# A change to a kernel

A Trainium2 kernel in Tile for eight cores. Each change is traced through the code before it is run; then its result is given, and at the end why.

## The inputs

From the reference program:

~~~python
kernel_name = 'mk_decoder_postln_d1_seqx_r8_92580d'
~~~

The reference program's inputs, by name, type and shape, before any split over the cores:

~~~text
x: bfloat16 [32, 56, 128]
ctx_1024: bfloat16 [32, 1500, 128]
L0_attn_w_qkv: bfloat16 [128, 384]
L0_attn_proj_matrix: bfloat16 [16, 8, 32]
L0_attn_w_out: bfloat16 [128, 128]
L0_attn_b_out: bfloat16 [128]
L0_xattn_Wq: bfloat16 [128, 128]
L0_xattn_bq: bfloat16 [128]
L0_xattn_Wk: bfloat16 [128, 128]
L0_xattn_bk: bfloat16 [128]
L0_xattn_Wv: bfloat16 [128, 128]
L0_xattn_bv: bfloat16 [128]
L0_xattn_Wo: bfloat16 [128, 128]
L0_xattn_bo: bfloat16 [128]
L0_ffn_W1: bfloat16 [128, 512]
L0_ffn_b1: bfloat16 [512]
L0_ffn_quantum_phases: bfloat16 [512]
L0_ffn_quantum_weights_real: bfloat16 [512]
L0_ffn_quantum_weights_imag: bfloat16 [512]
L0_ffn_W2: bfloat16 [512, 128]
L0_ffn_b2: bfloat16 [128]
~~~

## The kernel

This version passes the check below. Parts that the changes do not touch are left out, as marked.

~~~python
import contextlib
import numpy as np
import ml_dtypes
import concourse.bass as bass
from concourse import mybir
BF = mybir.dt.bfloat16
F32 = mybir.dt.float32
ACT = mybir.ActivationFunctionType
ALU = mybir.AluOpType
ENG = mybir.EngineType
NQ = 56
NB = 4
KC = 125
NC = 12
TP = 2
EPS = 1e-5
MAGIC = 12582912.0
TWO_PI = float(2.0 * np.pi)
ROOT = float(np.sqrt(128.0))
SCALE = float(1.0 / np.sqrt(8.0))
def input_shard_spec():
    core = ("core_a", "core_b", "hbm")
    return {"x": (core, None, None), "ctx_1024": (core, None, None)}
def _constants():
    p = np.arange(128)[:, None]
    kvmask = (p // 32 == (np.arange(32)[None] // 8)).astype(np.float32)
    pmask = (p // 8 == np.arange(16)[None]).astype(np.float32)
    hmask = (p % 64 // 8 == np.arange(8)[None]).astype(np.float32)
    eps = np.float32(1e-8)
    parts = []
    for _ in range(3):
        h = np.float32(ml_dtypes.bfloat16(eps))
        parts.append(h)
        eps = np.float32(eps - h)
    zep = np.zeros((128, 32))
    zep[0:3] = np.array(parts)[:, None]
    root = np.float32(np.sqrt(128 * EPS))
    sep = np.zeros((128, 1))
    sep[0] = np.float32(ml_dtypes.bfloat16(root))
    sep[1] = root - sep[0]
    return np.concatenate([kvmask, pmask, zep, hmask, sep], 1).astype(ml_dtypes.bfloat16)
def _selections():
    m = np.arange(64)
    sel = np.zeros((128, 4, 64))
    for s in range(2):
        mine = m[m // 8 % 2 == s]
        sel[32 * (mine // 16) + mine % 16, s, mine] = 1
        sel[32 * (mine // 16) + 16 + mine % 16, 2 + s, mine] = 1
    return sel.reshape(128, 256).astype(ml_dtypes.bfloat16)
def kernel(tc, ins, outs):
    nc = tc.nc
    out = outs[0]
    x, ctx = ins["x"], ins["ctx_1024"]
    ca = nc.inline_tensor(_constants(), name="masks")
    cb = nc.inline_tensor(_selections(), name="selections")
    with contextlib.ExitStack() as es:
        one = es.enter_context(tc.tile_pool(name="one", bufs=1))
        wk = es.enter_context(tc.tile_pool(name="wk", bufs=3))
        pp = es.enter_context(tc.tile_pool(name="pp", bufs=5))
        ps_o = es.enter_context(tc.tile_pool(name="ps_o", bufs=1, space=bass.MemoryType.PSUM))
        ps_m = es.enter_context(tc.tile_pool(name="ps_m", bufs=3, space=bass.MemoryType.PSUM))
        head = es.enter_context(contextlib.ExitStack())
        ps_h = head.enter_context(tc.tile_pool(name="ps_h", bufs=4, space=bass.MemoryType.PSUM))
        es.enter_context(tc.manual_schedule(engines={ENG.PE, ENG.Activation, ENG.DVE, ENG.Pool, ENG.SP}))
        tiles = []
        def mtile(shape, dtype, tag, name):
            tiles.append(name)
            return ps_m.tile(shape, dtype, tag=tag, name=name)
        def mm(o, l, r, start=True, stop=True, **kw):
            return nc.tensor.matmul(o, l, r, start=start, stop=stop, skip_group_check=True, **kw)
        def mmc(o, l, r, start=True, stop=True):
            m = l.shape[-1]
            for j in range(0, m, 32):
                e = min(j + 32, m)
                mm(o[j:e], l[:, j:e], r, start, stop)
        def vcopy(o, i):
            return nc.vector.tensor_copy(out=o, in_=i)
        def acopy(o, i):
            return nc.scalar.copy(out=o, in_=i)
        def flat(t):
            return t.rearrange("p a b -> p (a b)")
        ident = one.tile([128, 128], BF, name="ident")
# ... lines 83 to 85 left out
        xt = one.tile([128, 2, 128], BF, name="xt")
        nc.vector.memset(xt[:], 0.0)
        xv = x.rearrange("(a b) n d -> b n a d", b=2)
        csa = one.tile([128, 89], BF, name="csa")
        kvmask, pmask, zep, hmask = csa[:, 0:32], csa[:, 32:48], csa[:, 48:80], csa[:, 80:88]
        sep = csa[:, 88:89]
        wqkv = one.tile([128, 384], BF, name="wqkv")
        proj = one.tile([128, 32], BF, name="proj")
        wraw = one.tile([128, 4, 128], BF, name="wraw")
        wout = one.tile([128, 128], BF, name="wout")
        w1 = one.tile([128, 512], BF, name="w1")
        w2 = one.tile([128, 4, 128], BF, name="w2")
        rows = one.tile([32, 128], BF, name="rows")
        brow = one.tile([128, 4, 128], BF, name="brow")
        b1row = one.tile([128, 512], BF, name="b1row")
        nc.vector.memset(rows[:], 0.0)
        nc.vector.memset(brow[:], 0.0)
        KEY = [0, 0, 0, 4]
        cT = [one.tile([128, 1504], BF, name=f"cT{b}") for b in range(NB)]
        kT = [one.tile([128, 1500], BF, name=f"kT{b}") for b in range(NB)]
        wT = one.tile([128, 4, 128], BF, name="wT")
        wvT, wqT, woT, wkT = (wT[:, i, :] for i in range(4))
        vv = [one.tile([128, NC, 8, 32], BF, name=f"vv{b}") for b in range(NB)]
        va = [one.tile([128, 4, 64], BF, name=f"va{b}") for b in range(NB)]
        def rows_of(b):
            return slice(64 * (b % 2), 64 * (b % 2) + NQ)
        crows = ctx.rearrange("b k d -> (b k) d")
        def load_ctx(b, lo, hi):
            r = 1500 * b - KEY[b]
            nc.sync.dma_start_transpose(out=cT[b][:, lo:hi], in_=crows[r + lo:r + hi])
        def load_w(e, i, n):
            e.dma_start(out=wraw[:, i, :], in_=ins["L0_xattn_" + n][:, :])
# ... lines 118 to 141 left out
        for b in range(4):
            nc.gpsimd.memset(vv[b][:, :, :, 16:32], 1.0)
        for b in (2, 3):
            nc.gpsimd.memset(va[b][:], 0.0)
            nc.gpsimd.memset(va[b][rows_of(b), :, 32:64], 1.0)
        nc.gpsimd.memset(b1row[:], 0.0)
        yc, dg = one.tile([128, 128], BF, name="yca"), one.tile([128, NQ], BF, name="dga")
        for t in (yc, dg):
            nc.vector.memset(t[:], 0.0)
        mhalf = one.tile([128, 1], F32, name="mhalf")
        nc.vector.memset(mhalf[:], -0.5)
        magic = one.tile([128, 1], F32, name="magic")
        nc.vector.memset(magic[:], MAGIC)
        epsc = one.tile([128, 1], F32, name="epsc")
        nc.vector.memset(epsc[:], EPS)
        ones = one.tile([128, 128], BF, name="ones")
        nc.vector.memset(ones[:], 1.0)
        for b in range(2):
            nc.vector.memset(va[b][:], 0.0)
            nc.vector.memset(va[b][rows_of(b), :, 32:64], 1.0)
        x1b = one.tile([128, 2, 128], BF, name="x1b")
        x2b = one.tile([128, 2, 128], BF, name="x2b")
        x2T = one.tile([128, 2, 128], BF, name="x2T")
        frac = one.tile([128, 2, 4, 128], F32, name="frac")
        ob = one.tile([128, 2, 128], BF, name="ob")
        mine = one.tile([128, 128], BF, name="mine")
        mine2 = one.tile([NQ, 128], BF, name="mine2")
        last = one.tile([NQ, 128], BF, name="last")
        got, got1, got2 = (one.tile([NQ // TP, 8, TP * 128], BF, name=f"got{b}") for b in range(3))
        hello = one.tile([NQ // TP, 8, TP * 2], BF, name="hello")
        gotl = one.tile([NQ // TP, 8, TP * 128], BF, name="gotl")
        nc.vector.memset(x1b[:], 0.0)
        pbd = one.tile([128, 16, 32], BF, name="pbd")
        vecs = one.tile([128, 32], F32, name="vecs")
        hmf = one.tile([128, 8], F32, name="hmf")
        qbd = [one.tile([128, 8, NQ], BF, name=f"qbd{b}") for b in range(NB)]
        hb = one.tile([128, 512], BF, name="hb")
        dgt, dgh = (one.tile([128, NQ], BF, name=n) for n in ("dgt", "dgh"))
        means = one.tile([128, 8], F32, name="means")
        def center(w, k):
            n, m = w.shape[1], means[0:w.shape[0], k:k + w.shape[1]]
            nc.vector.tensor_reduce(out=m, in_=w, axis=mybir.AxisListType.X, op=ALU.add)
            nc.gpsimd.tensor_scalar(out=m, in0=m, scalar1=1.0 / 128, scalar2=None, op0=ALU.mult)
            nc.gpsimd.tensor_tensor(out=w, in0=w, in1=m.unsqueeze(2).broadcast_to([w.shape[0], n, 128]), op=ALU.subtract)
        def root_mean_square(py, sl, name):
            sq = wk.tile([128, 129], BF, tag="sq", name="sq" + name)
            ss = wk.tile([128, 1], F32, tag="ss", name="ss" + name)
            rs = wk.tile([128, 1], F32, tag="rs", name="rs" + name)
            nc.scalar.activation(out=sq[sl], in_=py[sl, 0:129], func=ACT.Square, accum_out=ss[sl])
            nc.gpsimd.tensor_tensor(out=rs[sl], in0=ss[sl], in1=mhalf[sl], op=ALU.pow)
            return ss, rs
        ste = [one.tile([128, 9], F32, name=f"ste{i}") for i in range(4)]
        def rstd_eps(mv, sl):
            rs = wk.tile([128, 1], F32, tag="rs", name="rse")
            nc.gpsimd.tensor_tensor(out=rs[sl], in0=mv[sl, 1:2], in1=mhalf[sl], op=ALU.pow)
            return rs
        def rstd_of(mv, sl, on_act, name):
            rs = wk.tile([128, 1], F32, tag="rs", name="rs" + name)
            if on_act:
                nc.scalar.activation(out=rs[sl], in_=mv[sl, 1:2], func=ACT.Ln, bias=epsc[sl])
                nc.scalar.activation(out=rs[sl], in_=rs[sl], func=ACT.Exp, scale=-0.5)
            else:
                nc.gpsimd.tensor_scalar(out=rs[sl], in0=mv[sl, 1:2], scalar1=EPS, scalar2=None, op0=ALU.add)
                nc.gpsimd.tensor_tensor(out=rs[sl], in0=rs[sl], in1=mhalf[sl], op=ALU.pow)
            return rs
        def stats(r, sl, name):
            st = wk.tile([128, 6], F32, tag="st", name="st" + name)
            mv = wk.tile([128, 2], F32, tag="mv", name="mv" + name)
            nc.vector.bn_stats(out=st[sl], in_=r)
            nc.vector.bn_aggr(out=mv[sl], in_=st[sl])
            return mv
        def normed(o, py, sl, mv, rs):
            return nc.vector.tensor_scalar(out=o, in0=py, scalar1=mv[sl, 0:1], scalar2=rs[sl], op0=ALU.subtract, op1=ALU.mult)
        def transpose(o, i, col):
            k, m = i.shape[0], i.shape[-1]
            idn = ident[0:k, 0:k] if k == 128 or i.base_partition() == 0 else ident[64:64 + k, 64:64 + k]
            if not col:
                return nc.tensor.transpose(o, i, idn)
            for j in range(0, m, 32):
                e = min(j + 32, m)
                nc.tensor.transpose(o[j:e], i[:, j:e], idn)
        qf = [one.tile([128, 4, 128], BF, name=f"qf{a}") for a in range(2)]
        kfs = [None, None]
        def features(a, first):
# ... lines 226 to 230 left out
            xT = wk.tile([128, 128], BF, tag="xT", name="xT")
# ... lines 232 to 238 left out
            kqT = wk.tile([128, 2, 128], BF, tag="kqT", name="kqT")
# ... lines 240 to 245 left out
            ke = wk.tile([128, 512], BF, tag="ke", name="ke")
            kr = wk.tile([128, 512], BF, tag="kr", name="kr")
            qe = wk.tile([128, 4, 128], BF, tag="qe", name="qe")
            if first:
                pk = [ps_h.tile([128, 256], F32, tag="h", name="pk") for i in range(2)]
# ... lines 251 to 278 left out
        def attend(b, first):
# ... lines 280 to 288 left out
            km = wk.tile([128, 8, 32], BF, tag="kvm", name="kvm")
# ... lines 290 to 298 left out
            zr = wk.tile([128, NQ], F32, tag="zr", name="zr")
            nc.vector.reciprocal(out=zr[:], in_=pa[:, 1, :])
            aT = wk.tile([128, NQ], BF, tag="aT", name="aT")
            nc.vector.tensor_tensor(out=aT[:], in0=pa[:, 0, :], in1=zr[:], op=ALU.mult)
            if first:
                py = tile([128, 128], F32, tag=tag, name="py")
# ... lines 305 to 308 left out
                py = tile([128, 128], F32, tag=tag, name="py")
# ... lines 310 to 314 left out
            x1T = wk.tile([128, NQ], BF, tag="x1T", name="x1T")
# ... lines 316 to 348 left out
        def context(b, c):
            return cT[b][:, KEY[b] + KC * c:KEY[b] + KC * c + KC]
        def score(o, b, u, k, q, start=True, stop=True):
            h = slice(64 * u, 64 * u + 64)
            return mm(o, kT[b][h, k], flat(qbd[b][h, q]), start, stop)
        def keys(b, first):
            for g in range(3):
                p = (ps_h.tile if first else mtile)([128, 500], F32, tag="h" if first else "m", name="pk")
                (mm if first else mmc)(p[:], wkT, cT[b][:, KEY[b] + 500 * g:KEY[b] + 500 * g + 500])
                (acopy if first else vcopy)(kT[b][:, 500 * g:500 * g + 500], p[:])
                yield
        def values(b, first):
            for g in range(3):
                p = mtile([128, 4, 128], F32, tag="m", name="pvv")
                for c in range(4):
                    (mm if first else mmc)(p[:KC, c, :], context(b, 4 * g + c), wvT)
                (acopy if first else vcopy)(vv[b][:KC, 4 * g:4 * g + 4, :, 0:16],
                                            p[:KC].rearrange("k c (g d) -> k c g d", d=16))
                yield 270, 600, 0
        turnb = one.tile([128, 4, NQ], F32, name="turnb")
        recs = one.tile([128, 48 + NQ], F32, name="recs")
        nc.gpsimd.memset(recs[:], 1.0)
        cl = one.tile([128, 48 + NQ], F32, name="cl")
        good = one.tile([128, 48 + NQ], BF, name="good")
        def clip(w):
            nc.vector.tensor_scalar(out=cl[:, w], in0=recs[:, w], scalar1=1e25, scalar2=1e-25, op0=ALU.min, op1=ALU.max)
        def compare(w):
            nc.vector.tensor_tensor(out=good[:, w], in0=cl[:, w], in1=recs[:, w], op=ALU.is_equal)
        def after(b, po):
            a, h, sl = b // 2, 64 * (b % 2), rows_of(b)
            oc = wk.tile([128, 4, NQ], BF, tag="oc", name="oc")
# ... lines 380 to 393 left out
            oT = wk.tile([128, NQ], BF, tag="oT", name="oT")
# ... lines 395 to 405 left out
            yield 0, 320, 0
            pt = mtile([128, 128], BF, tag="m", name="ptx")
            transpose(pt[:], x2b[:, a, :], True)
            vcopy(x2T[:, a, sl], pt[:, sl])
            yield 70, 100, 0
            ph = mtile([128, 4, NQ], F32, tag="m", name="ph")
            for c in range(4):
                cs = slice(128 * c, 128 * c + 128)
                m_(ph[:, c, :], w1[:, cs], x2T[:, a, sl], True, True)
            t = wk.tile([128, 4, NQ], F32, tag="t", name="t")
            n = wk.tile([128, 4, NQ], F32, tag="n", name="n")
            e = nc.gpsimd
            nc.vector.scalar_tensor_tensor(out=t[:], in0=ph[:], scalar=0.1 / TWO_PI, in1=turnb[:], op0=ALU.mult, op1=ALU.add)
            e.tensor_scalar(out=n[:], in0=t[:], scalar1=MAGIC, scalar2=MAGIC, op0=ALU.add, op1=ALU.subtract)
            e.tensor_tensor(out=frac[:, a, :, sl], in0=t[:], in1=n[:], op=ALU.subtract)
            if b == 2:
                clip(slice(0, 48))
                compare(slice(0, 48))
            yield 260, 350, 0
        def after_last(b, po):
            a, sl = b // 2, rows_of(b)
            oc = [wk.tile([128, 2, NQ], BF, tag=f"oc{r}", name=f"oc{r}") for r in range(2)]
            pv = po.rearrange("p (r s n) -> p r s n", r=2, s=2)
            vcopy(oc[0][:], pv[:, 0])
            vcopy(oc[1][:], pv[:, 1])
            py = ps_t.tile([128, 129], F32, tag="t", name="pyx")
            pT = mtile([128, NQ], F32, tag="m", name="pyT")
            mm(py[sl, 0:128], ones[:, 0:NQ], brow[:, 1, :], True, False)
            mm(py[sl, 0:128], bvb[:], woT, False, False)
            mm(py[sl, 0:128], ident[:, sl], x1b[:, a, :], False, False)
            mm(py[sl, 128:129], ones[:, 0:NQ], sep, False, True)
            mm(pT[:], brow[:, 1, :], ones[:, 0:NQ], True, False)
            mm(pT[:], woT, bvb[:], False, False)
            mm(pT[:], x1b[:, a, :], ident[:, sl], False, False)
            yield
            pn = mtile([128, 2, NQ], F32, tag="m", name="pn")
            for r in range(2):
                for t in (1, 0):
                    for k in range(2):
                        mm(pn[64 * r:64 * r + 64, t, :], sel[:, 2 * t + k, :], oc[r][:, k, :], t == 1 and k == 0, True)
            rec = recs[:, 48:48 + NQ]
            nc.vector.reciprocal(out=rec, in_=pn[:, 1, :])
            yield
            oT = wk.tile([128, NQ], BF, tag="oT", name="oT")
            nc.vector.tensor_tensor(out=oT[:], in0=pn[:, 0, :], in1=rec, op=ALU.mult)
            yield
            mm(py[sl, 0:128], oT[:], woT, False, True)
            mm(pT[:], woT, oT[:], False, True)
            yT = wk.tile([128, NQ], BF, tag="yT", name="yT")
            vcopy(yT[:], pT[:])
            rs = root_mean_square(py, sl, "x")[1]
            yield
            yc = wk.tile([128, 128], BF, tag="yc", name="yc")
            nc.vector.tensor_scalar(out=yc[sl], in0=py[sl, 0:128], scalar1=ROOT, scalar2=None, op0=ALU.mult)
            yield
            ht = [mtile([128, 256], F32, tag="m", name="ht0"), ps_o.tile([128, 512], F32, tag="o", name="ht1")[:, 0:256]]
            for k in range(2):
                mm(ht[k][sl], yT[:], w1[:, 256 * k:256 * k + 256])
                (vcopy, acopy)[k](hb[sl, 256 * k:256 * k + 256], ht[k][sl])
            yield
            for t, k in ((dgt, ROOT * 0.1 / TWO_PI), (dgh, ROOT)):
                nc.vector.tensor_scalar(out=t[sl], in0=ident[sl, sl], scalar1=rs[sl], scalar2=k, op0=ALU.mult, op1=ALU.mult)
            nc.gpsimd.tensor_scalar(out=x2b[sl, a, :], in0=yc[sl], scalar1=rs[sl], scalar2=None, op0=ALU.mult)
            yield
            ph = [mtile([128, 2, NQ], F32, tag="m", name="ph0"), ps_o.tile([128, 512], F32, tag="o", name="ph1")[:, 0:2 * NQ].rearrange("p (c n) -> p c n", c=2)]
            for k in range(2):
                for i in range(2):
                    mm(ph[k][:], ident[:], turns[:, i, 2 * k:2 * k + 2].unsqueeze(2).broadcast_to([128, 2, NQ]), i == 0, False)
            yield
            for c in range(4):
                mm(ph[c // 2][:, c % 2, :], hb[:, 128 * c:128 * c + 128], dgt[:], False, True)
            yield
            n = [wk.tile([128, 2, NQ], F32, tag=f"n{k}", name=f"n{k}") for k in range(2)]
            nc.vector.tensor_scalar(out=n[0][:], in0=ph[0][:], scalar1=MAGIC, scalar2=None, op0=ALU.add)
            nc.scalar.activation(out=n[1][:], in_=ph[1][:], func=ACT.Identity, bias=magic[:])
            yield
            for k in range(2):
                nc.vector.scalar_tensor_tensor(out=frac[:, a, 2 * k:2 * k + 2, sl], in0=n[k][:], scalar=MAGIC, in1=ph[k][:],
                                               op0=ALU.subtract, op1=ALU.subtract)
            yield
        fl = one.tile([1, 1], mybir.dt.int32, name="fl")
        def count():
            clip(slice(48, 48 + NQ))
            yield
            compare(slice(48, 48 + NQ))
            yield
            pc = mtile([128, 48 + NQ], F32, tag="m", name="pc")
            mm(pc[0:1, :], ones[:, 0:1], good[:])
            yield
            nc.vector.tensor_reduce(out=fl[:], in_=pc[0:1, :], axis=mybir.AxisListType.X, op=ALU.min)
            yield
        pbm = one.tile([128, 896], BF, name="pbm")
        ocm = one.tile([128, 4, NQ], BF, name="ocm")
        mx = one.tile([112, 8, 3], F32, name="mx")
        mxs = one.tile([112, 8], F32, name="mxs")
        mxb = one.tile([112, 16], BF, name="mxb")
        hsel = one.tile([16, 8], BF, name="hsel")
        recm = one.tile([128, 4, 4], F32, name="recm")
        neg = one.tile([16, KC], BF, name="neg")
        bd = one.tile([16, 8, 112], BF, name="bd")
        oTm = one.tile([128, NQ], BF, name="oTm")
        stm = one.tile([128, 6], F32, name="stm")
        mvm = one.tile([128, 2], F32, name="mvm")
        rsm = one.tile([128, 1], F32, name="rsm")
        tm, nm = (one.tile([128, 4, NQ], F32, name=n) for n in ("tm", "nm"))
        def with_max():
            p0, p1, p2 = ps = [ps_t.tile([128, 512], F32, tag="t", name="pmx") for _ in range(3)]
            v, s, p, order = nc.vector, nc.scalar, nc.tensor, tc.alloc_semaphore("order")
            X = mybir.AxisListType.X
# ... lines 515 to 517 left out
            def on(e, *work):
                stages.append((e, work))
            def rowmax(b, h):
                hs = slice(64 * (h // 4), 64 * (h // 4) + 64)
                on(p, *[lambda g=g: mm(ps[g][:112, 0:500], flat(qbd[b][hs, 2 * (h % 4):2 * (h % 4) + 2]),
                                       kT[b][hs, 500 * g:500 * g + 500]) for g in range(3)])
                on(v, *[lambda g=g: v.tensor_reduce(out=mx[:, h, g:g + 1], in_=ps[g][:112, 0:500], axis=X, op=ALU.max)
                        for g in range(3)])
            def chunk_scores(b, c):
                for u in range(2):
                    score(ps[u][:KC, 0:448], b, u, slice(KC * c, KC * c + KC), slice(0, 8), True, False)
                    i = mm(ps[u][:KC, 0:448], neg[:], flat(bd[:, 4 * u:4 * u + 4]), False, True)
                return i
            def chunk(b, c):
                on(p, lambda: chunk_scores(b, c))
                on(s, *[lambda u=u: s.activation(out=pbm[:KC, 448 * u:448 * u + 448], in_=ps[u][:KC, 0:448], func=ACT.Exp, scale=SCALE)
                        for u in range(2)])
                on(p, lambda: products_av(b, c, p2, pbm))
            def row(b):
# ... lines 537 to 565 left out
                on(s, lambda: s.activation(out=rsm[sl], in_=rsm[sl], func=ACT.Exp, scale=-0.5))
                on(v, lambda: normed(x2b[sl, a, :], p0[sl, 0:128], sl, mvm, rsm))
                on(p, lambda: mm(p1[:, 0:NQ], x2b[sl, a, :], ident[sl, sl]))
                on(v, lambda: vcopy(x2T[:, a, sl], p1[:, 0:NQ]))
                ph = p0[:, 0:4 * NQ].rearrange("p (c n) -> p c n", c=4)
                for c in range(4):
                    cs = slice(128 * c, 128 * c + 128)
                    on(p, lambda c=c, cs=cs: mm(ph[:, c, :], w1[:, cs], x2T[:, a, sl], True, True))
                on(v, lambda: v.scalar_tensor_tensor(out=tm[:], in0=ph, scalar=0.1 / TWO_PI, in1=turnb[:], op0=ALU.mult, op1=ALU.add))
                on(v, lambda: v.tensor_scalar(out=nm[:], in0=tm[:], scalar1=MAGIC, scalar2=MAGIC, op0=ALU.add, op1=ALU.subtract))
                on(v, lambda: v.tensor_tensor(out=frac[:, a, :, sl], in0=tm[:], in1=nm[:], op=ALU.subtract))
            on(v, lambda: v.memset(neg[:], -1.0))
            on(v, lambda: v.tensor_tensor(out=hsel[:], in0=ident[0:16, 0:8], in1=ident[0:16, 8:16], op=ALU.add))
            for b in range(NB):
                row(b)
            with tc.tile_critical(name="with_max", done={(order, len(stages)): used}):
                for k, (e, work) in enumerate(stages):
                    if k:
                        e.wait_ge(order, k)
# ... lines 585 to 587 left out
        turn = one.tile([128, 4], F32, name="turn")
        tmp = one.tile([128, 4], F32, name="tmp")
        sc = one.tile([128, 2, 4], F32, name="sc")
        wrs, wis = (one.tile([128, 4], F32, name=n) for n in ("wrs", "wis"))
        turns = one.tile([128, 2, 4], BF, name="turns")
        b1c = one.tile([128, 4], F32, name="b1c")
        sel = one.tile([128, 4, 64], BF, name="sel")
        bvb = one.tile([128, NQ], BF, name="bvb")
        def phases():
            p = nc.gpsimd
            p.tensor_scalar(out=turn[:], in0=vecs[:, 4:8], scalar1=1.0 / TWO_PI, scalar2=None, op0=ALU.mult)
            p.tensor_scalar(out=tmp[:], in0=turn[:], scalar1=MAGIC, scalar2=MAGIC, op0=ALU.add, op1=ALU.subtract)
            p.tensor_tensor(out=sc[:, 0, :], in0=turn[:], in1=tmp[:], op=ALU.subtract)
            p.tensor_scalar(out=sc[:, 1, :], in0=sc[:, 0, :], scalar1=0.25, scalar2=None, op0=ALU.add)
            p.tensor_scalar(out=tmp[:], in0=sc[:, 1, :], scalar1=MAGIC, scalar2=MAGIC, op0=ALU.add, op1=ALU.subtract)
            p.tensor_tensor(out=sc[:, 1, :], in0=sc[:, 1, :], in1=tmp[:], op=ALU.subtract)
            p.tensor_scalar(out=tmp[:], in0=vecs[:, 12:16], scalar1=0.1, scalar2=None, op0=ALU.mult)
            p.tensor_tensor(out=wrs[:], in0=vecs[:, 8:12], in1=tmp[:], op=ALU.mult)
            p.tensor_tensor(out=wis[:], in0=vecs[:, 12:16], in1=tmp[:], op=ALU.mult)
        def biased():
            pb1 = mtile([128, 4], F32, tag="m", name="pb1")
            mmc(pb1[0:32, 0:1], w2[:, 3, 0:32], ones[:, 0:1])
            for c in range(4):
                mmc(pb1[:, c:c + 1], b1row[:, 128 * c:128 * c + 128], ones[:, 0:1])
            vcopy(b1c[:], pb1[:])
            vcopy(bvb[:], vecs[:, 1:2].broadcast_to([128, NQ]))
            p = nc.gpsimd
            p.tensor_scalar(out=b1c[:], in0=b1c[:], scalar1=0.1 / TWO_PI, scalar2=None, op0=ALU.mult)
            p.tensor_tensor(out=turn[:], in0=sc[:, 0, :], in1=b1c[:], op=ALU.add)
            p.tensor_copy(out=turnb[:], in_=turn[:].unsqueeze(2).broadcast_to([128, 4, NQ]))
            p.tensor_copy(out=turns[:, 0, :], in_=turn[:])
            p.tensor_tensor(out=turn[:], in0=turn[:], in1=turns[:, 0, :], op=ALU.subtract)
            p.tensor_copy(out=turns[:, 1, :], in_=turn[:])
            yield
            center(brow[0:1, 1:3, :], 4)
            yield
            center(w2[:, 0:2, :], 0)
            yield
            center(w2[:, 2:4, :], 2)
            yield
            center(wT[:, 2:3, :], 6)
            yield
        def load_vecs():
            pv = mtile([128, 32], BF, tag="m", name="pvec")
            nc.tensor.transpose(pv[:], rows[:], ident[0:32, 0:32])
            vcopy(vecs[:], pv[:])
        junk = ps_o.tile([128, 512], F32, tag="o", name="junk")
        def warm(n):
            for _ in range(n):
                mm(junk[:, 0:64], ones[:], ones[:, 0:64])
        f0, s0, s1 = features(0, True), attend(0, True), attend(1, False)
        v0, k0 = values(0, True), keys(0, True)
# ... lines 640 to 679 left out
        ps_s = main.enter_context(tc.tile_pool(name="ps_s", bufs=2, space=bass.MemoryType.PSUM, reuse_waits="tile"))
        AV_, S_, E_ = 223, 310, 800
        FEATURES = [(70, 150, 0, 1), (200, 750, 0, 2), (260, 0, 0, 1, 478), (270, 800, 0, 1, 478), (0, 820, 0, 0)]
        ATTEND = [(140, 340, 0, 1), (110, 680, 0, 1), (210, 400, 900, 1), (0, 320, 0, 0), (70, 100, 0, 1), (30, 560, 0, 1)]
        KEYS = [(260, 585, 0, 1)] * 3
        VALUES = [(270, 600, 0, 1)] * 3
        AFTER = [(0, 350, 0, 0), (270, 700, 0, 1), (70, 200, 0, 1), (210, 400, 900, 1), (0, 320, 0, 0), (70, 100, 0, 1),
# ... lines 687 to 690 left out
        FAR = 10 ** 9
        def add(g, costs, dls, ready=0):
            side.append({"g": g, "c": list(costs), "d": list(dls), "t": ready, "held": []})
        def begin(e):
            t = max(clock["pe"], e["t"])
            n = e["c"][0][3]
            return max(t, sorted(free)[n - 1]) if n else t
# ... lines 698 to 723 left out
        def step():
            clock["start"] = max(clock["act"], clock["pe"] + 190)
            clock["act"] = clock["start"] + E_
            clock["pe"] += AV_
            while True:
                end = max(clock["act"], clock["start"] + E_) - 190 - S_ + 40
                able = [e for e in side if begin(e) + e["c"][0][0] <= end]
                if not able:
                    break
                part(min(able, key=lambda e: e["d"][0]))
        def scores(prev):
            clock["pe"] = max(clock["pe"], prev + 60) + S_
        def finish(i):
            while True:
                due = [e for e in side if e["d"][0] <= i]
                if not due:
                    break
                part(min(due, key=lambda e: begin(e)))
        def by(last, n, gap=1.0):
            return [last - gap * (n - 1 - i) for i in range(n)]
        def both(f, *more):
            yield from f
            for m in more:
                add(*m, clock["dve"])
        def clears():
            for t in (hb, dgt, dgh):
                nc.vector.memset(t[:], 0.0)
            for t in (ob, x2b):
                nc.vector.memset(t[:], 0.0)
            yield
            for h in (NQ, 64 + NQ):
                nc.vector.memset(x2T[:, :, h:h + 8], 0.0)
                nc.vector.memset(frac[:, :, :, h:h + 8], 0.0)
            yield
            for t in (mine, mine2, last):
                nc.vector.memset(t[:], 0.0)
            for t in ste:
                nc.vector.memset(t[:, 6:8], 0.0)
                nc.vector.memset(t[:, 8:9], 128 * EPS)
            yield
        nc.sync.dma_start(out=b1row[0:1, :], in_=ins["L0_ffn_b1"][None, :])
        nc.sync.dma_start(out=w1[:], in_=ins["L0_ffn_W1"][:, :])
        nc.sync.dma_start(out=w2[:], in_=ins["L0_ffn_W2"].rearrange("(c p) d -> p c d", p=128))
        nc.gpsimd.dma_start(out=flat(sel[:]), in_=cb[:, :])
        add(s1, ATTEND, by(11, 6))
        add(keys(1, False), KEYS, (10, 14, 18))
        add(biased(), [(20, 250, 0, 1)] + [(0, 330, 0, 0)] * 4, (21, 22, 23, 24, 25), 12000)
# ... lines 771 to 779 left out
        def products_av(b, c, po, pt_):
            for r in range(2):
                for j in range(4):
                    g = 4 * r + j
                    i = mm(po[32 * j:32 * j + 32, 112 * r:112 * r + 112], vv[b][:KC, c, g, :], pt_[:KC, 112 * g:112 * g + 112],
                       c == 0 and r == 0, c == NC - 1)
            return i
        def busy():
            mm(cur[0][:, 384:512], ones[:], ones[:], False, True)
        def flush():
            b, c, pt_ = pend.pop(0)
            if c == 0:
                cur[0] = ps_o.tile([128, 512], F32, tag="o", name=f"po{b}")
            po = cur[0][:, 0:224]
            if b == NB - 1 and c == NC - 1:
                for _ in range(6):
                    busy()
# ... lines 797 to 802 left out
        for b in range(NB):
            for c in range(NC):
                finish(12 * b + c)
                s = ps_s.tile([128, 2, 512], F32, tag="s", name="s")
                pb = pp.tile([128, 896], BF, tag="p", name="p")
                for u in range(2):
                    score(s[:KC, u, 0:448], b, u, slice(KC * c, KC * c + KC), slice(0, 8))
                scores(clock["start"])
                nc.scalar.activation(out=pb[:KC].rearrange("p (u k) -> p u k", u=2), in_=s[:KC, :, 0:448],
                                     func=ACT.Exp, scale=SCALE)
                pend.append((b, c, pb))
                if len(pend) > 2:
# ... lines 815 to 819 left out
        main.close()
        cc = es.enter_context(tc.collective(replica_groups=[list(range(8))], shared_outs=[got[:], got1[:], got2[:], gotl[:], hello[:]], sems=5))
        ps_t = es.enter_context(tc.tile_pool(name="ps_t", bufs=4, space=bass.MemoryType.PSUM, reuse_waits="tile"))
        sn = one.tile([128, 2, 4], F32, name="sn")
        av = one.tile([128, 4], F32, name="av")
        dA = one.tile([128, 4, 128], BF, name="dA")
        sb = one.tile([128, 2, 4, 128], BF, name="sb")
        def sines(a, w, c=slice(0, 4), scale=TWO_PI):
            nc.scalar.activation(out=sb[:, a, c, w], in_=frac[:, a, c, w], func=ACT.Sin, scale=scale)
        def ffn(a, w, o, st, tile, tag, parts, fast=False):
            n = w.stop - w.start
            sl = slice(0, n)
            k = 4 // parts
            pz = [ps_t.tile([128, k, n], F32, tag="t", name="pz") for _ in range(parts)]
            for c in range(4):
                cs = slice(128 * c, 128 * c + 128)
                mm(pz[c // k][:, c % k, :], b1row[:, cs], ones[:, 0:n], c % k == 0, False)
                if fast:
                    mm(pz[c // k][:, c % k, :], hb[:, cs], dgh[:], False, False)
                else:
                    mm(pz[c // k][:, c % k, :], w1[:, cs], x2T[:, a, w], False, False)
            yield
            ab = wk.tile([128, 4, 128], BF, tag="ab", name="ab")
            for c in range(4):
                mm(pz[c // k][:, c % k, :], dA[:, c, :], sb[:, a, c, w], False, True)
            for i in range(parts):
                nc.scalar.activation(out=ab[:, k * i:k * i + k, 0:n], in_=pz[i][:], func=ACT.Relu)
            yield
            py = tile([128, 129], F32, tag=tag, name="pyf")
            mm(py[sl, 0:128], ones[:, 0:n], brow[:, 2, :], True, False)
            mm(py[sl, 0:128], ident[w, w], x2b[w, a, :], False, False)
            if fast:
                mm(py[sl, 128:129], ones[:, 0:n], sep, False, True)
            yield
            for c in range(4):
                mm(py[sl, 0:128], ab[:, c, 0:n], w2[:, c, :], False, c == 3)
                if c % 2:
                    yield
            if fast:
                ss, rs = root_mean_square(py, sl, "f")
                yc = wk.tile([128, 128], F32, tag="ycf", name="ycf")
                nc.vector.tensor_scalar(out=yc[sl], in0=py[sl, 0:128], scalar1=ROOT, scalar2=None, op0=ALU.mult)
                yield ss
                nc.vector.tensor_scalar(out=o, in0=yc[sl], scalar1=rs[sl], scalar2=None, op0=ALU.mult)
                yield
                return
            mv = wk.tile([128, 2], F32, tag="mv", name="mve")
            nc.vector.bn_stats(out=st[sl, 0:6], in_=py[sl, 0:128])
            yield
            nc.vector.bn_aggr(out=mv[sl], in_=st[sl])
            rs = rstd_eps(mv, sl)
            yield mv
            normed(o, py[sl, 0:128], sl, mv, rs)
            yield
        def broadcast(k, o, i):
            return cc.remote_dma_broadcast_einops(o, i, remote_sem=cc.sems[k], repeat="R (q t) f -> S q R (t f)", sizes={"t": TP})
        ov = out.rearrange("(r a b) (q t) d -> b a q r (t d)", a=2, b=2, t=TP)
        pace = one.tile([1, 1], F32, name="pace")
        def store(e, b, i):
            e.dma_start(out=ov[b % 2, b // 2], in_=i)
        w0, w2_, w3 = slice(0, 128), slice(0, NQ), slice(64, 64 + NQ)
        halves = [slice(0, 2), slice(2, 4)]
        send = [lambda: broadcast(3, hello[:], ones[0:NQ, 0:2]),
                lambda: [broadcast(0, got[:], mine[rows_of(0)]), broadcast(4, got1[:], mine[rows_of(1)])],
                lambda: broadcast(1, got2[:], mine2[:]), lambda: broadcast(2, gotl[:], last[:])]
        def forwards(tile, tag, fast=False):
            return (ffn(0, w0, mine[:], ste[0], tile, tag, 2), ffn(1, w2_, mine2[:], ste[1], ps_t.tile, "t", 1),
                    ffn(1, w3, last[:], ste[2], tile, tag, 2, fast))
        def amplitude(c):
            if c == 3:
                return nc.vector.tensor_scalar(out=dA[:, c, :], in0=ident[:], scalar1=av[:, c:c + 1], scalar2=None, op0=ALU.mult)
            return nc.scalar.activation(out=dA[:, c, :], in_=ident[:], func=ACT.Copy, scale=av[:, c:c + 1])
        g3, (f0, f2, f3), cn = after_last(3, cur[0][:, 0:224]), forwards(mtile, "m", True), count()
        next(g3)
        nc.scalar.activation(out=sn[:], in_=sc[:], func=ACT.Sin, scale=TWO_PI)
        sines(0, w0)
        sines(1, w2_)
        nc.gpsimd.tensor_tensor(out=av[:], in0=sn[:, 1, :], in1=wrs[:], op=ALU.mult)
        nc.gpsimd.tensor_tensor(out=tmp[:], in0=sn[:, 0, :], in1=wis[:], op=ALU.mult)
        nc.gpsimd.tensor_tensor(out=av[:], in0=av[:], in1=tmp[:], op=ALU.add)
        amplitude(0)
        next(g3)
        next(g3)
        next(f0)
        next(cn)
        next(cn)
        amplitude(3)
        next(g3)
        next(cn)
        next(f2)
        amplitude(1)
        amplitude(2)
        next(cn)
        next(g3)
# ... lines 914 to 919 left out
        with tc.If(rv < 128, preferred_fallthrough_block=False) as bad:
# ... lines 921 to 923 left out
            sines(0, w0)
            sines(1, slice(0, 128))
            incs = [send[0]()]
            for k, g in enumerate(forwards(ps_t.tile, "t")):
                for _ in g:
                    pass
                incs.append(send[k + 1]())
        with bad.Else():
            send[0]()
            next(g3)
            next(f2)
            next(f0)
            next(f3)
            next(f0)
            next(f0)
            next(g3)
            next(f0)
            for c in halves:
                sines(1, w3, c, -TWO_PI)
            for _ in range(4):
                next(f2)
            next(f0)
            next(f2)
            next(f3)
            next(f0)
            send[1]()
            for _ in range(3):
                next(f3)
            ss = next(f3)
            acopy(pace[:], ss[0:1, 0:1])
            next(f2)
            send[2]()
            next(f3)
# ... lines 957 to 960 left out
        cc.wait_inc(cc.sems[4], incs[1][1], acquire=[got1[:]])
        cc.wait_inc(cc.sems[1], incs[2], acquire=[got2[:]])
        store(nc.scalar, 1, got1[:])
        store(nc.scalar, 2, got2[:])
        cc.wait_inc(cc.sems[2], incs[3], acquire=[gotl[:]])
        store(nc.sync, 3, gotl[:])
~~~

## The check

Each version is built for the chip and then run in the instruction-level simulator with its race detector on. The run must end, and the outputs must be finite and agree with the reference within bounds. A version can fail by a data race, a semaphore race, a deadlock, NaN or inf, wrong values, a read of memory that it has not written, or a refusal by the build. The simulator fills memory that was never written with NaN and refuses most reads of bytes that still belong to an earlier tile. Tile gives a tile its slot at its first write; tiles of one tag take their slots in the order in which the code first writes them, while other ready work may be reordered; a deadlock over slots is found when the kernel is built. The race detector takes semaphore waits and drains, with what follows from them, as order. Queue order serves between TensorE's matmuls and transposes, except in the row-tile case below; on another engine it does not order a compute instruction's write after an earlier compute instruction's read, whatever the distance. It also counts as data races, when nothing orders them, two engines on one PSUM bank and 32-partition quadrant, reads included; two matmuls from different row tiles of one tiling mode into one bank and quadrant; and two Pool instructions in which different Q7 cores both read or both write the same 16 partitions, the cores being counted from each operand's start partition. A wait on an engine's compute instruction covers its earlier compute instructions. Most reads of SBUF or PSUM bytes last written under another tensor's name are refused, padding included.

## Change 1, to the kernel above

~~~diff
--- before.py
+++ after.py
@@ -41,12 +41,13 @@
     return np.concatenate([kvmask, pmask, zep, hmask, sep], 1).astype(ml_dtypes.bfloat16)
 def _selections():
     m = np.arange(64)
-    sel = np.zeros((128, 4, 64))
-    for s in range(2):
-        mine = m[m // 8 % 2 == s]
-        sel[32 * (mine // 16) + mine % 16, s, mine] = 1
-        sel[32 * (mine // 16) + 16 + mine % 16, 2 + s, mine] = 1
-    return sel.reshape(128, 256).astype(ml_dtypes.bfloat16)
+    sel = np.zeros((128, 2, 4, 128))
+    for r in range(2):
+        for s in range(2):
+            mine = m[m // 8 % 2 == s]
+            sel[32 * (mine // 16) + mine % 16, r, s, 64 * r + mine] = 1
+            sel[32 * (mine // 16) + 16 + mine % 16, r, 2 + s, 64 * r + mine] = 1
+    return sel.reshape(128, 1024).astype(ml_dtypes.bfloat16)
 def kernel(tc, ins, outs):
     nc = tc.nc
     out = outs[0]
@@ -166,7 +167,7 @@
         ob = one.tile([128, 2, 128], BF, name="ob")
         mine = one.tile([128, 128], BF, name="mine")
         mine2 = one.tile([NQ, 128], BF, name="mine2")
-        last = one.tile([NQ, 128], BF, name="last")
+        last = one.tile([128, 128], BF, name="last")
         got, got1, got2 = (one.tile([NQ // TP, 8, TP * 128], BF, name=f"got{b}") for b in range(3))
         hello = one.tile([NQ // TP, 8, TP * 2], BF, name="hello")
         gotl = one.tile([NQ // TP, 8, TP * 128], BF, name="gotl")
@@ -176,6 +177,8 @@
         hmf = one.tile([128, 8], F32, name="hmf")
         qbd = [one.tile([128, 8, NQ], BF, name=f"qbd{b}") for b in range(NB)]
         hb = one.tile([128, 512], BF, name="hb")
+        oTl, yTl = (one.tile([128, 128], BF, name=n) for n in ("oTl", "yTl"))
+        relu = [one.tile([128, 4, 128], BF, name=f"relu{i}") for i in range(2)]
         dgt, dgh = (one.tile([128, NQ], BF, name=n) for n in ("dgt", "dgh"))
         means = one.tile([128, 8], F32, name="means")
         def center(w, k):
@@ -430,44 +433,42 @@
             vcopy(oc[1][:], pv[:, 1])
             py = ps_t.tile([128, 129], F32, tag="t", name="pyx")
             pT = mtile([128, NQ], F32, tag="m", name="pyT")
-            mm(py[sl, 0:128], ones[:, 0:NQ], brow[:, 1, :], True, False)
-            mm(py[sl, 0:128], bvb[:], woT, False, False)
-            mm(py[sl, 0:128], ident[:, sl], x1b[:, a, :], False, False)
-            mm(py[sl, 128:129], ones[:, 0:NQ], sep, False, True)
+            mm(py[:, 0:128], ones[:], brow[:, 1, :], True, False)
+            mm(py[:, 0:128], bvb[:], woT, False, False)
+            mm(py[:, 0:128], ident[:], x1b[:, a, :], False, False)
+            mm(py[:, 128:129], ones[:], sep, False, True)
             mm(pT[:], brow[:, 1, :], ones[:, 0:NQ], True, False)
-            mm(pT[:], woT, bvb[:], False, False)
+            mm(pT[:], woT, bvb[:, 0:NQ], False, False)
             mm(pT[:], x1b[:, a, :], ident[:, sl], False, False)
             yield
             pn = mtile([128, 2, NQ], F32, tag="m", name="pn")
             for r in range(2):
                 for t in (1, 0):
                     for k in range(2):
-                        mm(pn[64 * r:64 * r + 64, t, :], sel[:, 2 * t + k, :], oc[r][:, k, :], t == 1 and k == 0, True)
+                        mm(pn[:, t, :], sel[:, r, 2 * t + k, :], oc[r][:, k, :], r == 0 and t == 1 and k == 0, r == 1)
             rec = recs[:, 48:48 + NQ]
             nc.vector.reciprocal(out=rec, in_=pn[:, 1, :])
             yield
-            oT = wk.tile([128, NQ], BF, tag="oT", name="oT")
-            nc.vector.tensor_tensor(out=oT[:], in0=pn[:, 0, :], in1=rec, op=ALU.mult)
-            yield
-            mm(py[sl, 0:128], oT[:], woT, False, True)
-            mm(pT[:], woT, oT[:], False, True)
-            yT = wk.tile([128, NQ], BF, tag="yT", name="yT")
-            vcopy(yT[:], pT[:])
+            nc.vector.tensor_tensor(out=oTl[:, sl], in0=pn[:, 0, :], in1=rec, op=ALU.mult)
+            yield
+            mm(py[:, 0:128], oTl[:], woT, False, True)
+            mm(pT[:], woT, oTl[:, sl], False, True)
+            vcopy(yTl[:, sl], pT[:])
             rs = root_mean_square(py, sl, "x")[1]
             yield
             yc = wk.tile([128, 128], BF, tag="yc", name="yc")
             nc.vector.tensor_scalar(out=yc[sl], in0=py[sl, 0:128], scalar1=ROOT, scalar2=None, op0=ALU.mult)
             yield
-            ht = [mtile([128, 256], F32, tag="m", name="ht0"), ps_o.tile([128, 512], F32, tag="o", name="ht1")[:, 0:256]]
-            for k in range(2):
-                mm(ht[k][sl], yT[:], w1[:, 256 * k:256 * k + 256])
-                (vcopy, acopy)[k](hb[sl, 256 * k:256 * k + 256], ht[k][sl])
+            ht = [mtile([128, 192], F32, tag="m", name="ht0"), ps_o.tile([128, 512], F32, tag="o", name="ht1")[:, 0:320]]
+            for k, hs in enumerate((slice(0, 192), slice(192, 512))):
+                mm(ht[k][:], yTl[:], w1[:, hs])
+                (vcopy, acopy)[k](hb[:, hs], ht[k][:])
             yield
             for t, k in ((dgt, ROOT * 0.1 / TWO_PI), (dgh, ROOT)):
                 nc.vector.tensor_scalar(out=t[sl], in0=ident[sl, sl], scalar1=rs[sl], scalar2=k, op0=ALU.mult, op1=ALU.mult)
             nc.gpsimd.tensor_scalar(out=x2b[sl, a, :], in0=yc[sl], scalar1=rs[sl], scalar2=None, op0=ALU.mult)
             yield
-            ph = [mtile([128, 2, NQ], F32, tag="m", name="ph0"), ps_o.tile([128, 512], F32, tag="o", name="ph1")[:, 0:2 * NQ].rearrange("p (c n) -> p c n", c=2)]
+            ph = [mtile([128, 2, NQ], F32, tag="m", name=f"ph{k}") for k in range(2)]
             for k in range(2):
                 for i in range(2):
                     mm(ph[k][:], ident[:], turns[:, i, 2 * k:2 * k + 2].unsqueeze(2).broadcast_to([128, 2, NQ]), i == 0, False)
@@ -591,8 +592,8 @@
         wrs, wis = (one.tile([128, 4], F32, name=n) for n in ("wrs", "wis"))
         turns = one.tile([128, 2, 4], BF, name="turns")
         b1c = one.tile([128, 4], F32, name="b1c")
-        sel = one.tile([128, 4, 64], BF, name="sel")
-        bvb = one.tile([128, NQ], BF, name="bvb")
+        sel = one.tile([128, 2, 4, 128], BF, name="sel")
+        bvb = one.tile([128, 128], BF, name="bvb")
         def phases():
             p = nc.gpsimd
             p.tensor_scalar(out=turn[:], in0=vecs[:, 4:8], scalar1=1.0 / TWO_PI, scalar2=None, op0=ALU.mult)
@@ -610,7 +611,7 @@
             for c in range(4):
                 mmc(pb1[:, c:c + 1], b1row[:, 128 * c:128 * c + 128], ones[:, 0:1])
             vcopy(b1c[:], pb1[:])
-            vcopy(bvb[:], vecs[:, 1:2].broadcast_to([128, NQ]))
+            vcopy(bvb[:], vecs[:, 1:2].broadcast_to([128, 128]))
             p = nc.gpsimd
             p.tensor_scalar(out=b1c[:], in0=b1c[:], scalar1=0.1 / TWO_PI, scalar2=None, op0=ALU.mult)
             p.tensor_tensor(out=turn[:], in0=sc[:, 0, :], in1=b1c[:], op=ALU.add)
@@ -746,8 +747,8 @@
             for m in more:
                 add(*m, clock["dve"])
         def clears():
-            for t in (hb, dgt, dgh):
-                nc.vector.memset(t[:], 0.0)
+            for t in [dgt, dgh, oTl, yTl] + relu:
+                nc.gpsimd.memset(t[:], 0.0)
             for t in (ob, x2b):
                 nc.vector.memset(t[:], 0.0)
             yield
@@ -764,7 +765,7 @@
         nc.sync.dma_start(out=b1row[0:1, :], in_=ins["L0_ffn_b1"][None, :])
         nc.sync.dma_start(out=w1[:], in_=ins["L0_ffn_W1"][:, :])
         nc.sync.dma_start(out=w2[:], in_=ins["L0_ffn_W2"].rearrange("(c p) d -> p c d", p=128))
-        nc.gpsimd.dma_start(out=flat(sel[:]), in_=cb[:, :])
+        nc.gpsimd.dma_start(out=sel[:].rearrange("p r s m -> p (r s m)"), in_=cb[:, :])
         add(s1, ATTEND, by(11, 6))
         add(keys(1, False), KEYS, (10, 14, 18))
         add(biased(), [(20, 250, 0, 1)] + [(0, 330, 0, 0)] * 4, (21, 22, 23, 24, 25), 12000)
@@ -828,7 +829,7 @@
             nc.scalar.activation(out=sb[:, a, c, w], in_=frac[:, a, c, w], func=ACT.Sin, scale=scale)
         def ffn(a, w, o, st, tile, tag, parts, fast=False):
             n = w.stop - w.start
-            sl = slice(0, n)
+            sl = w
             k = 4 // parts
             pz = [ps_t.tile([128, k, n], F32, tag="t", name="pz") for _ in range(parts)]
             for c in range(4):
@@ -839,20 +840,20 @@
                 else:
                     mm(pz[c // k][:, c % k, :], w1[:, cs], x2T[:, a, w], False, False)
             yield
-            ab = wk.tile([128, 4, 128], BF, tag="ab", name="ab")
+            ab = relu[w.start // 64] if a else wk.tile([128, 4, 128], BF, tag="ab", name="ab")
             for c in range(4):
                 mm(pz[c // k][:, c % k, :], dA[:, c, :], sb[:, a, c, w], False, True)
             for i in range(parts):
-                nc.scalar.activation(out=ab[:, k * i:k * i + k, 0:n], in_=pz[i][:], func=ACT.Relu)
+                nc.scalar.activation(out=ab[:, k * i:k * i + k, w], in_=pz[i][:], func=ACT.Relu)
             yield
             py = tile([128, 129], F32, tag=tag, name="pyf")
-            mm(py[sl, 0:128], ones[:, 0:n], brow[:, 2, :], True, False)
-            mm(py[sl, 0:128], ident[w, w], x2b[w, a, :], False, False)
+            mm(py[:, 0:128], ones[:], brow[:, 2, :], True, False)
+            mm(py[:, 0:128], ident[:], x2b[:, a, :], False, False)
             if fast:
-                mm(py[sl, 128:129], ones[:, 0:n], sep, False, True)
+                mm(py[:, 128:129], ones[:], sep, False, True)
             yield
             for c in range(4):
-                mm(py[sl, 0:128], ab[:, c, 0:n], w2[:, c, :], False, c == 3)
+                mm(py[:, 0:128], ab[:, c, :], w2[:, c, :], False, c == 3)
                 if c % 2:
                     yield
             if fast:
@@ -881,13 +882,14 @@
         halves = [slice(0, 2), slice(2, 4)]
         send = [lambda: broadcast(3, hello[:], ones[0:NQ, 0:2]),
                 lambda: [broadcast(0, got[:], mine[rows_of(0)]), broadcast(4, got1[:], mine[rows_of(1)])],
-                lambda: broadcast(1, got2[:], mine2[:]), lambda: broadcast(2, gotl[:], last[:])]
+                lambda: broadcast(1, got2[:], mine2[:]), lambda: broadcast(2, gotl[:], last[w3])]
         def forwards(tile, tag, fast=False):
             return (ffn(0, w0, mine[:], ste[0], tile, tag, 2), ffn(1, w2_, mine2[:], ste[1], ps_t.tile, "t", 1),
-                    ffn(1, w3, last[:], ste[2], tile, tag, 2, fast))
+                    ffn(1, w3, last[w3], ste[2], tile, tag, 2, fast))
         def amplitude(c):
-            if c == 3:
-                return nc.vector.tensor_scalar(out=dA[:, c, :], in0=ident[:], scalar1=av[:, c:c + 1], scalar2=None, op0=ALU.mult)
+            if c % 2:
+                e = nc.vector if c == 3 else nc.gpsimd
+                return e.tensor_scalar(out=dA[:, c, :], in0=ident[:], scalar1=av[:, c:c + 1], scalar2=None, op0=ALU.mult)
             return nc.scalar.activation(out=dA[:, c, :], in_=ident[:], func=ACT.Copy, scale=av[:, c:c + 1])
         g3, (f0, f2, f3), cn = after_last(3, cur[0][:, 0:224]), forwards(mtile, "m", True), count()
         next(g3)
@@ -898,6 +900,7 @@
         nc.gpsimd.tensor_tensor(out=tmp[:], in0=sn[:, 0, :], in1=wis[:], op=ALU.mult)
         nc.gpsimd.tensor_tensor(out=av[:], in0=av[:], in1=tmp[:], op=ALU.add)
         amplitude(0)
+        amplitude(1)
         next(g3)
         next(g3)
         next(f0)
@@ -907,7 +910,6 @@
         next(g3)
         next(cn)
         next(f2)
-        amplitude(1)
         amplitude(2)
         next(cn)
         next(g3)
@@ -931,7 +933,6 @@
         with bad.Else():
             send[0]()
             next(g3)
-            next(f2)
             next(f0)
             next(f3)
             next(f0)
@@ -940,13 +941,16 @@
             next(f0)
             for c in halves:
                 sines(1, w3, c, -TWO_PI)
-            for _ in range(4):
-                next(f2)
+            next(f2)
             next(f0)
             next(f2)
             next(f3)
+            next(f2)
+            next(f2)
             next(f0)
             send[1]()
+            next(f2)
+            next(f2)
             for _ in range(3):
                 next(f3)
             ss = next(f3)
~~~

### Trace

**Step 1. The hunks in order.**
- `_selections`: the table becomes (128, 2, 4, 128), 1024 bf16 columns.
- `last`: from [56,128] to [128,128].
- New `one` tiles `oTl`, `yTl` [128,128] and `relu` (two of [128,4,128]).
- `after_last`: `py`, `ht`, `hb` now take all 128 rows, and so does each matmul into `pn`; `oTl`/`yTl` replace `oT`/`yT`; the split of `ht` is 192/320; `ph1` moves from tag "o" to tag "m".
- `sel` [128,2,4,128], `bvb` [128,128], its copy widened.
- `clears`: `hb` leaves; `dgt`, `dgh`, `oTl`, `yTl`, `relu` are cleared on Pool.
- The `sel` DMA is rearranged to match.
- `ffn`: `sl = w`; `py` takes 128 rows; `ab` comes from `relu` when a is 1.
- `send` and `forwards`: `last[w3]`.
- `amplitude(1)` goes to Pool and earlier.
- Else: the `next(f2)` calls are moved.

**Step 2. Selection and `pn`.** For r=1, s=0, the columns are 64 + mine, so the r=1 matmul adds zeros to rows 0–63 and its values to rows 64–127. All eight matmuls write 128 partitions. The first issued, r=0, t=1, k=0, carries start. It clears the whole bank, as the Trainium skill's PSUM page says of `first_mm`. The t=0 columns then find clear bits and overwrite; later writes add. `sel` is 4·128·2 = 1024 columns, equal to the table's 1024. The numbers close.

**Step 3. `py` and `oTl`.** `mm(py[:, 0:128], ident[:], x1b[:, a, :], False, False)` reads all rows of `x1b[:, a, :]`, which is set by `memset(x1b[:], 0.0)` at the start. `oTl[:, sl]` writes columns 64–119; columns 0–63 and 120–127 come from the Pool memset of `oTl`. `bvb` is written whole by the widened copy. The call with `pT` takes `bvb[:, 0:NQ]`, a 56-column operand against a 56-column output. Column 128 of `py` is written for every row. All are legal.

**Step 4. `hb` without its memset.** `mm(ht[k][:], yTl[:], w1[:, hs])` gives 128 rows, and the copies fill columns 0–191 and 192–511, so `hb` has no unwritten byte. Rows outside 64–119 are zero because `yTl` is zero there. `ht1` takes 320·4 = 1280 bytes of a 2048-byte bank. `dgt` and `dgh` are zero outside `sl` through the Pool memset. Closed.

**Step 5. Slots of tag "m" (three).** The order in the printed lines is pT, pn, pc, then ht0, ph0, ph1. ht0 takes pn's slot, last read by the `oTl` product. ph0 takes pT's, last read by `vcopy(yTl[:, sl], pT[:])`. ph1 takes pc's, read by the reduction into `fl`, and that `next(cn)` is issued before `next(g3)` number 5, so it precedes. The `pyf` of f0 then takes ht0's slot. Lines 914–919 are left out, and the exact place of stages 6 to 9 is among them. No cycle shows in the printed part.

**Step 6. Slots of tag "t" (four).** pyx, two pz of f0, one pz of f2 fill four. f3's two pz need pyx (last read by `yc` and the Square) and f0's first pz, whose Relu is in f0's second stage. f2's `pyf` takes f0's second pz. f2's own pz, read later now, is not needed by these. The number of `next(f2)` in Else is 1+1+2+2+1 = 7, and before it was 1+4+1+1 = 7, so f2 still reaches its eighth stage before `send[2]()`.

**Step 7. `ffn` with `sl = w`, a=0 and f2.** For f0, w = 0:128, nothing moves. For f2, w = 0:56, `relu[0]` receives columns 0–55, the rest zero from `clears`. `py` reads all `ab` columns, all written. The product with `ident[:]` reads every row of `x2b`, cleared whole by the vector memset. The operands of `normed` start at partition 0 both sides.

**Step 8. f3, w = 64:120.** `relu[64 // 64]` is `relu[1]`, columns 64–119 written, the rest cleared. `py` is 128 rows. In the fast form, `root_mean_square(py, sl, "f")` allocates a new `ss` tile and runs
`nc.scalar.activation(out=sq[sl], in_=py[sl, 0:129], func=ACT.Square, accum_out=ss[sl])`.
With sl = 64:120 the accumulator output fills partitions 64–119 of `ssf` only. Then `yc[sl]` and `o = last[w3]` start at 64 alike, and `rs[sl]` is at 64 too. Those close.

**Step 9. Who else reads that `ss`?** The generator does `yield ss`, and Else does
`ss = next(f3)` followed by `acopy(pace[:], ss[0:1, 0:1])`.
f3's count: stage 1, stage 2, three in the loop, so this is stage 6, the one that yields `ss`. It reads partition 0. Before the change sl was `slice(0, n)`, 0 to 55, so partition 0 was written by the accumulator output. Now it is not. Could another writer cover it under this name? `ss` is a fresh `wk` tile, and between allocation and the read only the Square writes it. No memset touches it, and the diff leaves the `acopy` line as it was. If the slot served an earlier `ss` tile, such as `ssx` (rows 64–119 as well), partition 0 still does not belong to `ssf`: it is either never written or holds another tile's bytes. Either is refused.

**Step 10. Is the path taken?** The read is in `bad.Else()`, the branch for rv not below 128. The lines that load rv are left out, but `count` sums equality over 128 partitions, so 128 is the ordinary value and Else is the ordinary branch. The read is also built in any case.

**Step 11. The remaining places.** `amplitude(1)` on Pool reads `ident` and `av`, both in SBUF, and writes `dA`, start partition 0 throughout; the av chain precedes it on Pool with Tile's dependencies. `broadcast(2, gotl[:], last[w3])` has 56 rows, as before. The Pool memsets in `clears` start at partition 0 and touch SBUF. Nothing here fails sooner on every schedule.

**Step 12. Weighing.** The arithmetic of the widening holds. The certain fault is the pacing copy: f3's statistics moved to partitions 64–119 while the copy still reads partition 0 of `ss`, on the usual branch. A wrong value would not follow from it, since `pace` feeds nothing printed; the read itself is the offence. The forecast is a refused read of unwritten memory.

Verdict before the run: it reads memory that it has not written, or goes out of bounds (chance of passing: 4 in 100).

### Result

The version read memory that it had not written, or went out of bounds.

~~~text
concourse.bass_interp.WorkerFailure: Worker process crashed during simulation: 1 (exit code 1), 2 (exit code 1), 3 (exit code 1), 4 (exit code 1), 6 (exit code 1), 7 (exit code 1), 8 (exit code 1)
Worker 1 raised RuntimeError: Attempt to read data for sbuf tensor ssf_3476 (id: 237) accessed memory that's uninitialized
(The other workers' errors are in this exception's `raised`, and on stderr.)
~~~

## Trying a fix

Step 9 found it. The message's `ssf_3476` is the tile named "ss" + "f", filled by the Square only at `sl` = 64:120 now that `sl = w`, while `acopy(pace[:], ss[0:1, 0:1])` reads partition 0. The copy has to read a row that this Square writes; 64 is the first.

~~~diff
--- before.py
+++ after.py
@@ -955,5 +955,5 @@
                 next(f3)
             ss = next(f3)
-            acopy(pace[:], ss[0:1, 0:1])
+            acopy(pace[:], ss[64:65, 0:1])
             next(f2)
             send[2]()
~~~

Row 64 is the first of the accumulator output, so the copy reads written bytes and still follows the Square; shape, slots and counts stay. Its input starts at 64 and its output at 0, both quadrant starts. The crash may have hidden another fault: `amplitude(1)` now runs on Pool from partition 0, and the later `pow` of "x" starts at 64 with differently counted cores, with no printed wait on `amplitude(1)` between them. That keeps the chance moderate. Chance of passing: 68 in 100.

The patched version passed the check.

The pass confirms that the copy now reads a written row, and that the check accepts an input starting at partition 64 with an output at partition 0; the patched version was not run on a chip. The patch cures the fault and gives up no part of the change. The forecast's worry about `amplitude(1)` on Pool brought no report; that does not show which order protects it. No other printed line reads a yielded tile at a fixed partition.

## Why change 1 failed

The deciding rule comes from the check: most reads of memory that the version has not written, such as this copy's, are refused, even when nothing uses the value. Before the change `sl` was 0 to 55, so the pacing copy's fixed partition 0 lay among the rows that the accumulator output wrote.

On a chip the copy would take stale bytes into `pace`, which no printed line reads, so the printed code shows only the checker objecting. This is not run on a chip, and a few later lines are left out.

The trace in hindsight. Step 9 decided it: it counted f3's stages to the sixth, paired the rows of the accumulator output with the row of the copy, and found no other writer. Step 10 placed the read on the ordinary branch. Both hold. Step 5 rests partly on left-out lines for stages 6 to 9 of `g3`; the pass of the patched version, with those slots unaltered, shows that build and simulator accept them.

To carry over. When a change moves a helper's results to other partitions, check every consumer of the tiles it returns or yields, including a copy made only for pacing, for a partition index that stayed fixed.
